# A change to a kernel

A Trainium2 kernel in Tile. Each change is traced through the code before it is run; then its result is given, and at the end why.

## The inputs

From the reference program:

~~~python
kernel_name = 'mk_macaron_d2_jaxref_r8_5292e3'
~~~

The reference program's inputs, by name, type and shape:

~~~text
L0_attn_x: float32 [2, 512, 512]
L0_attn_norm_w: float32 [512]
L0_attn_in_proj_w: float32 [18560, 512]
L0_attn_conv_w: float32 [10240, 4]
L0_attn_conv_b: float32 [10240]
L0_attn_dt_bias: float32 [128]
L0_attn_A_log: float32 [128]
L0_attn_Dp: float32 [128]
L0_attn_gnorm_w: float32 [8192]
L0_attn_out_proj_w: float32 [512, 8192]
L0_ffn_w1: int32 [5504, 64]
L0_ffn_s1: float32 [11008]
L0_ffn_w2: int32 [5504, 64]
L0_ffn_s2: float32 [11008]
L0_ffn_w3: int32 [5504, 64]
L0_ffn_s3: float32 [11008]
L1_attn_Wq: float32 [512, 512]
L1_attn_Wk: float32 [128, 512]
L1_attn_Wv: float32 [128, 512]
L1_attn_Wo: float32 [512, 512]
L1_ffn_Wq: float32 [64, 512]
L1_ffn_Wr: float32 [48, 64]
L1_ffn_aux_keys: float32 [128, 64]
L1_ffn_aux_values: float32 [128, 512]
L1_ffn_Wvd: float32 [32, 512]
L1_ffn_Wvu: float32 [512, 32]
L1_ffn_Wu1: float32 [128, 512]
L1_ffn_bu1: float32 [128]
L1_ffn_Wu2: float32 [1, 128]
L1_ffn_bu2: float32 [1]
L1_ffn_gate_w1: float32 []
L1_ffn_gate_bias: float32 []
L1_ffn_log_rel: float32 [128]
~~~

## The kernel

This version passes the check below. Parts that the changes do not touch are left out, as marked.

~~~python
from contextlib import ExitStack, contextmanager
import numpy as np
import concourse.bacc as bacc
import concourse.bass as bass
import concourse.tile as tile
from concourse import mybir
from concourse.bass_utils import run_bass_kernel_spmd as run_spmd
F32 = mybir.dt.float32
BF16 = mybir.dt.bfloat16
F32R = mybir.dt.float32r
I32 = mybir.dt.int32
AF = mybir.ActivationFunctionType
ALU = mybir.AluOpType
AX = mybir.AxisListType
P = 128
NB, S, D = 2, 512, 512
NT = NB * S // P
NC = S // P
# ... lines 19 to 24 left out
    tiles = [(k[4 * i : 4 * i + 4], [(n, 0, P)]) for n, k in enumerate(kinds) for i in range(2)]
# ... lines 26 to 49 left out
class Memory:
# ... lines 51 to 58 left out
        self.th, self.q, self.rq, self.at, self.wT = {}, {}, {}, {}, {}
# ... lines 60 to 84 left out
    def learn(self, b):
        nc, n, m = self.nc, self.n, self.m
        pz = self.k.ps("dd", [P, S], f"pmz{n}_{b}")
# ... lines 88 to 117 left out
    def query(self, b):
        nc, n, m = self.nc, self.n, self.m
        pq = self.k.ps("dd", [P, S], f"pmq{n}_{b}")
# ... lines 121 to 127 left out
    def route(self, b):
        nc, n, m, q = self.nc, self.n, self.m, self.q[b]
        pr = self.k.ps("dd", [P, S], f"pmr{n}_{b}")
# ... lines 131 to 137 left out
        ps = self.k.ps("y", [P, 2, NSLOT], f"psc{n}_{t}")
        nc.tensor.matmul(ps[:, 0, :], lhsT=self.rq[b][:, cs], rhs=m["rk"], start=True, stop=True)
        nc.tensor.matmul(ps[:, 1, :], lhsT=self.q[b][:, cs], rhs=m["m_keys"], start=True, stop=True)
        sc, at, rest = (
            self.pool.tile([P, NSLOT], F32, tag=x, name=f"{x}{n}_{t}", bufs=1 + (x == "at"))
            for x in ("sc", "at", "rest")
        )
        for i, (dst, size) in enumerate(((sc, RDIM), (at, BOT))):
            nc.vector.scalar_tensor_tensor(
                out=dst, in0=ps[:, i, :], scalar=1.0 / float(np.sqrt(size)), in1=m["rel"],
                op0=ALU.mult, op1=ALU.add,
            )
        top = self.pool.tile([P, 8], F32, tag="top", name=f"top{n}_{t}", bufs=2)
        nc.vector.max(out=top, in_=sc)
        nc.vector.match_replace(out=rest, in_to_replace=top, in_values=sc, imm_value=-3e38)
        nc.vector.tensor_tensor(out=rest, in0=rest, in1=sc, op=ALU.is_equal)
        nc.vector.scalar_tensor_tensor(
            out=at, in0=rest, scalar=-BIG, in1=at, op0=ALU.mult, op1=ALU.add
        )
        nc.vector.tensor_reduce(out=top[:, 0:1], in_=at, axis=AX.X, op=ALU.max, negate=True)
        nc.scalar.activation(
            at, at, AF.Exp, bias=top[:, 0:1], accum_out=self.sums[:, t : t + 1]
        )
        self.at[t] = at
    def weight(self, b, c):
        nc, n = self.nc, self.n
        if c == 0:
            self.wT[b] = self.work("wT", f"mw{n}_{b}")
        pw = self.k.ps("dd", [P, P], f"pmw{n}_{b}_{c}")
        nc.tensor.transpose(pw, self.at.pop(b * NC + c), self.k.ident)
        nc.scalar.copy(self.wT[b][:, c * P : (c + 1) * P], pw)
    def gate(self, b):
        nc, m = self.nc, self.m
        bs = slice(b * NC, (b + 1) * NC)
        g, sums = self.g[:, bs], self.sums[:, bs]
        nc.vector.tensor_scalar(
            out=g, in0=g, scalar1=1.0, scalar2=1.25, op0=ALU.add, op1=ALU.mult
        )
        nc.vector.tensor_tensor(out=g, in0=g, in1=self.u[:, bs], op=ALU.add)
        for one, two, op0, op1 in (
            (0.0, 5.0, ALU.max, ALU.min),
            (0.5, 1.0 / 1.5, ALU.subtract, ALU.mult),
            (0.0, 1.0, ALU.max, ALU.min),
        ):
            nc.vector.tensor_scalar(out=g, in0=g, scalar1=one, scalar2=two, op0=op0, op1=op1)
        nc.scalar.activation(g, g, AF.Tanh, bias=m["sc"][:, 2:3], scale=m["sc"][:, 1:2])
        nc.vector.reciprocal(sums, sums)
        nc.vector.tensor_scalar(
            out=g, in0=g, scalar1=1.0, scalar2=0.5, op0=ALU.add, op1=ALU.mult
        )
        nc.vector.scalar_tensor_tensor(
            out=g, in0=g, scalar=0.05, in1=g, op0=ALU.is_ge, op1=ALU.mult
        )
        nc.vector.scalar_tensor_tensor(
            out=g, in0=g, scalar=0.5, in1=sums, op0=ALU.mult, op1=ALU.mult
        )
    def add(self, t):
        nc = self.nc
        b, c = divmod(t, NC)
        po = self.k.ps("mm", [P, D], f"pmo{self.n}_{t}")
        nc.tensor.matmul(
            po, lhsT=self.wT[b][:, c * P : (c + 1) * P], rhs=self.m["slots"],
            start=True, stop=True,
        )
        x = self.k.x[t]
        nc.vector.scalar_tensor_tensor(
            out=x, in0=po, scalar=self.g[:, t : t + 1], in1=x, op0=ALU.mult, op1=ALU.add
        )
class Kernel:
    def __init__(self, tc, ctx, a, out):
        self.tc, self.nc, self.a, self.out = tc, tc.nc, a, out
        nc = self.nc
        self.const = ctx.enter_context(tc.tile_pool(name="const", bufs=1))
        self.xpool = ctx.enter_context(tc.tile_pool(name="xpool", bufs=1))
        self.dram = ctx.enter_context(
            tc.tile_pool(name="scratch", bufs=1, space=bass.MemoryType.DRAM)
        )
        masks = self.const.tile([P, 4, P], F32, name="masks")
        nc.sync.dma_start(out=masks, in_=a["masks"])
        self.ident = masks[:, 0, :]
        self.upper = masks[:, 1, :]
        self.below = masks[:, 2, :]
        self.ones = masks[:, 3, :]
        self.eps = self.const.tile([P, 2], F32, name="eps")
        nc.vector.memset(self.eps[:, 0:1], EPS)
        nc.vector.memset(self.eps[:, 1:2], 4.0 * EPS)
        self.npool = ctx.enter_context(tc.tile_pool(name="npool", bufs=1))
# ... lines 225 to 231 stand in the diff
            self.nc.sync.dma_start(out=self.x[t], in_=self.a["x"][t * P : (t + 1) * P, :])
    @contextmanager
    def ssm_const(self):
        with (
            self.tc.tile_pool(name="ssm_const", bufs=1) as pool,
            self.tc.tile_pool(name="early", bufs=1) as self.early,
        ):
            self.sc = pool
            self.small = pool.tile([P, 80 * 5 + 2 * NPT + KD], F32, name="small")
            self.later = pool.tile([P, S], F32, name="later")
            self.bias = pool.tile([P, 2, NH], F32, name="bias")
            yield
    @contextmanager
    def weights(self, name, w, w2):
        with (
            self.tc.tile_pool(name=f"w_{name}", bufs=w) as self.wpool,
            self.tc.tile_pool(name=f"w2_{name}", bufs=w2) as self.w2pool,
        ):
            yield
    @contextmanager
    def banks(self, name, **tags):
        with ExitStack() as ctx:
            self.psum = {
                tag: ctx.enter_context(
                    self.tc.tile_pool(name=f"{name}_{tag}", bufs=n, space=bass.MemoryType.PSUM)
                )
                for tag, n in tags.items()
            }
            yield
    def ps(self, tag, shape, name):
        if tag not in self.psum:
            tag = "s"
        return self.psum[tag].tile(shape, F32, tag=tag, name=name)
    def w(self, src, name):
        t = self.wpool.tile([P, KD, P], F32, tag="w", name=name)
        self.nc.sync.dma_start(out=t, in_=src)
        return t
    def w2(self, src, name):
        t = self.w2pool.tile([P, D], F32, tag="w2", name=name)
        self.nc.sync.dma_start(out=t, in_=src)
        return t
    def norm_parts(self, tag, each=None, gain=None, lazy=False):
        nc, pool = self.nc, self.npool
        mv = pool.tile([P, NT, 2], F32, tag="mv", name=f"mv_{tag}", bufs=2)
        rstd = pool.tile([P, NT], F32, tag="rstd", name=f"rstd_{tag}", bufs=2)
        new = lambda b: self.xpool.tile([P, KD, S], F32, tag=f"hT{b}", name=f"hT{b}_{tag}")
        hT = [None if lazy else new(b) for b in range(NB)]
        done = {}
        self.norm_values = mv, rstd
        def stats(t):
            st = pool.tile([P, 6], F32, tag="bnst", name=f"bnst_{tag}{t}", bufs=3)
            nc.vector.bn_stats(out=st, in_=self.x[t])
            nc.vector.bn_aggr(out=mv[:, t, :], in_=st)
        def root(t, to):
            nc.scalar.activation(
                rstd[:, t:to], mv[:, t:to, 1], AF.Sqrt, bias=self.eps[:, 0:1]
            )
        def centre(t):
            r = rstd[:, t : t + 1]
            h = pool.tile([P, D], F32, tag="h", name=f"h_{tag}{t}", bufs=3)
            nc.vector.tensor_scalar(
                out=h, in0=self.x[t], scalar1=mv[:, t, 0:1], scalar2=r,
                op0=ALU.subtract, op1=ALU.mult,
            )
            done[t] = h if each is None else each(t, h)
        def start(t):
            stats(t)
            root(t, t + 1)
            r = rstd[:, t : t + 1]
            nc.vector.reciprocal(r, r)
            centre(t)
        def over(t, to):
            nc.vector.reciprocal(rstd[:, t:to], rstd[:, t:to])
        self.norm_steps = stats, root, over, centre
        def turn(t, bank="tr"):
            h = done.pop(t)
            pt = self.ps(bank, [P, KD, P], f"hps_{tag}{t}")
            for k in range(KD):
                nc.tensor.transpose(pt[:, k, :], h[:, k * P : (k + 1) * P], self.ident)
            c = t % NC
# ... lines 312 to 316 left out
            else:
                nc.vector.tensor_tensor(
                    out=dst, in0=pt, in1=gain.unsqueeze(2).to_broadcast([P, KD, P]), op=ALU.mult
# ... lines 320 to 377 left out
        hT, _, turn = self.norm_parts(f"f{n}")
        return hT, self.norm_steps, turn
    def ffn(self, n, then=None, during=None):
# ... lines 381 to 441 left out
        def begin(ht):
            w1, w3, s, u = ws[ht]
            g = act[ht]
            x, r2, r7 = st[ht] = tuple(
                self.ps(tag, [P, S], f"f{tag}{n}_{ht}") for tag in ("mm", "dd", "y")
# ... lines 447 to 475 left out
        with tc.tile_pool(name=f"ffn{n}", bufs=2) as pool, self.in_order():
# ... lines 477 to 488 left out
            hT, steps, turn = self.normed or self.ffn_norm(n)
            stats, root, over, centre = steps
            self.normed = None
# ... lines 492 to 505 left out
            p0 = banks(0, "mm" if first else "y", "dd" if first else "y")
# ... lines 507 to 527 left out
            p1 = banks(1, "mm", "dd")
# ... lines 529 to 578 left out
    def ssm(self, hT, start, turn):
        tc, nc = self.tc, self.nc
        self.hT, self.start, self.turn = hT, start, turn
        with ExitStack() as ctx:
            self.sp = ctx.enter_context(tc.tile_pool(name="ssm", bufs=1))
            ctx.enter_context(self.banks("psum_s", tr=1, po=4, dd=1, mm=1, y=1))
# ... lines 585 to 613 left out
    def dt_z(self, b):
# ... lines 615 to 623 left out
        nc.vector.tensor_tensor(
            out=z[:, bs, :], in0=pz, in1=self.bias[:, 0:1, :].to_broadcast([P, NC, NH]), op=ALU.add
# ... lines 626 to 653 left out
    def a_dt(self, b):
# ... lines 655 to 661 left out
        nc.vector.scalar_tensor_tensor(
            out=e, in0=dt, scalar=-1.0, in1=self.bias[:, 1:2, :].to_broadcast([P, NC, NH]),
# ... lines 664 to 688 left out
    def ssm_setup(self, t, ht, hT):
        nc = self.nc
        if (t, ht) == (NC + 1, 1):
# ... lines 692 to 708 left out
            self.group_b(0, 0, late, "dd")
            self.group_c(0, 0, late, "dd")
# ... lines 711 to 721 left out
        elif (t, ht) == (NC + 3, 4):
            self.decay(0, "whole", "y")
            self.decay(0, "dt_end", "dd")
# ... lines 725 to 794 left out
    def group_cb(self, g, b, tag="tr"):
# ... lines 796 to 803 left out
        nc.vector.tensor_tensor(
            out=sh["CB"], in0=pc, in1=self.upper.unsqueeze(1).to_broadcast([P, NC, P]),
# ... lines 806 to 822 left out
    def times_c(self, cur):
# ... lines 824 to 828 left out
        self.nc.gpsimd.tensor_tensor(
            out=cur.Cs, in0=sh["CT"][:, P:].unsqueeze(1).to_broadcast([P, 2, S - P]),
# ... lines 831 to 840 left out
    def period(self, n):
        nc, sp, a = self.nc, self.sp, self.a
        at = lambda i: self.steps[i] if 0 <= i < len(self.steps) else None
        cur, p1, p2 = at(n), at(n - 1), at(n - 2)
        late = []
        if p1 is not None:
# ... lines 847 to 852 left out
            nc.vector.tensor_tensor(
                out=hc.rearrange(split, h=2), in0=p1.pt.rearrange(split, h=2),
                in1=dt.unsqueeze(3).to_broadcast([P, NC, 2, HP]), op=ALU.mult,
# ... lines 856 to 865 left out
        if cur is not None:
# ... lines 867 to 870 left out
            p = self.project(self.gw[OT_HID + cur.ct], b, f"cp_h{cur.n}", "dd")
# ... lines 872 to 892 left out
        if n == len(self.steps):
            self.gather(p2)
            hT, (stats, root, over, centre), turn = self.normed
# ... lines 896 to 1015 left out
        elif n == len(self.steps) + 1:
            self.normed[2](2, "dd")
            self.normed[2](3, "mm")
        elif n >= len(self.steps) - NC:
            if n == len(self.steps) - NC:
                self.normed = self.ffn_norm(1)
            self.normed[1][0](n - len(self.steps) + NC)
# ... lines 1023 to 1067 left out
        m["slots"] = pool.tile([P, D], F32, name="m_slots")
        nc.scalar.copy(m["slots"], p)
    def memory(self, n, then=None):
        nc, m = self.nc, self.m
        with self.tc.tile_pool(name=f"mem{n}", bufs=1) as pool:
# ... lines 1073 to 1099 left out
            for b in range(NB):
# ... lines 1101 to 1137 left out
                for c in range(NC):
                    t = b * NC + c
                    cs = slice(c * P, (c + 1) * P)
                    ps = self.ps("dd", [P, 2, NSLOT], f"psc{n}_{t}")
                    nc.tensor.matmul(ps[:, 0, :], lhsT=rq[:, cs], rhs=m["rk"], start=True, stop=True)
                    nc.tensor.matmul(
                        ps[:, 1, :], lhsT=q[:, cs], rhs=m["m_keys"], start=True, stop=True
                    )
                    sc, at = (
                        pool.tile([P, NSLOT], F32, tag=f"{x}", name=f"{x}{n}_{t}", bufs=2)
                        for x in ("sc", "at")
                    )
                    for i, (dst, size) in enumerate(((sc, RDIM), (at, BOT))):
                        nc.vector.scalar_tensor_tensor(
                            out=dst, in0=ps[:, i, :], scalar=1.0 / float(np.sqrt(size)),
                            in1=m["rel"], op0=ALU.mult, op1=ALU.add,
                        )
                    top = pool.tile([P, 8], F32, tag="top", name=f"top{n}_{t}", bufs=2)
                    rest = pool.tile([P, NSLOT], F32, tag="rest", name=f"rest{n}_{t}", bufs=2)
                    nc.vector.max(out=top, in_=sc)
                    nc.vector.match_replace(
                        out=rest, in_to_replace=top, in_values=sc, imm_value=-3e38
                    )
                    nc.vector.tensor_tensor(out=rest, in0=rest, in1=sc, op=ALU.is_equal)
                    nc.vector.scalar_tensor_tensor(
                        out=at, in0=rest, scalar=-BIG, in1=at, op0=ALU.mult, op1=ALU.add
                    )
                    nc.vector.tensor_reduce(
                        out=top[:, 0:1], in_=at, axis=AX.X, op=ALU.max, negate=True
                    )
                    nc.scalar.activation(
                        at, at, AF.Exp, bias=top[:, 0:1], accum_out=sums[:, t : t + 1]
                    )
                    nc.tensor.transpose(pw[:, c, :], at, self.ident)
                w = pool.tile([P, NC, P], F32, tag="wT", name=f"wT{n}_{b}", bufs=2)
                nc.scalar.copy(w, pw)
                wT.append(w)
            g = pool.tile([P, NT], F32, name=f"gate{n}")
            nc.scalar.activation(g, learned, AF.Tanh, bias=m["sc"][:, 0:1], scale=0.25)
            nc.vector.tensor_scalar(
                out=g, in0=g, scalar1=1.0, scalar2=1.25, op0=ALU.add, op1=ALU.mult
            )
            nc.vector.tensor_tensor(out=g, in0=g, in1=u, op=ALU.add)
            for one, two, op0, op1 in (
                (0.0, 5.0, ALU.max, ALU.min),
                (0.5, 1.0 / 1.5, ALU.subtract, ALU.mult),
                (0.0, 1.0, ALU.max, ALU.min),
            ):
                nc.vector.tensor_scalar(
                    out=g, in0=g, scalar1=one, scalar2=two, op0=op0, op1=op1
                )
            nc.scalar.activation(
                g, g, AF.Tanh, bias=m["sc"][:, 2:3], scale=m["sc"][:, 1:2]
            )
            nc.vector.tensor_scalar(
                out=g, in0=g, scalar1=1.0, scalar2=0.5, op0=ALU.add, op1=ALU.mult
            )
            nc.vector.scalar_tensor_tensor(
                out=g, in0=g, scalar=0.05, in1=g, op0=ALU.is_ge, op1=ALU.mult
            )
            nc.vector.reciprocal(sums, sums)
            nc.vector.scalar_tensor_tensor(
                out=g, in0=g, scalar=0.5, in1=sums, op0=ALU.mult, op1=ALU.mult
            )
            with self.in_order():
                if then is not None:
                    hT, _, turn = then()
                    stats, root, over, centre = self.norm_steps
                for t in range(NT):
                    b, c = divmod(t, NC)
                    po = self.ps("mm", [P, D], f"pmo{n}_{t}")
                    nc.tensor.matmul(
                        po, lhsT=wT[b][:, c, :], rhs=m["slots"], start=True, stop=True
                    )
                    nc.vector.scalar_tensor_tensor(
                        out=self.x[t], in0=po, scalar=g[:, t : t + 1], in1=self.x[t],
                        op0=ALU.mult, op1=ALU.add,
                    )
                    if then is None:
                        continue
                    stats(t)
                    if t % NC == NC - 1:
# ... lines 1220 to 1225 stand in the diff
                            centre(one)
                        for one in range(1, NC):
                            turn(one)
                if then is not None:
                    over(NC, NT)
                    for t in range(NC, NT - 1):
                        centre(t)
                    return hT, turn, centre
    def begin_last(self, pool):
        pairs = {}
        def work(tag, name):
            if tag == "wT":
                return pool.tile([P, S], F32, name=name)
            if self.tail is not None:
                return self.tail.tile([P, S], F32, name=name)
            if tag in ("acc", "q"):
                pair = self.ap.tile([P, 2, S], F32, tag="r2", name=name, bufs=2)
                pairs["th" if tag == "acc" else "rq"] = pair[:, 1, :]
                return pair[:, 0, :]
            return pairs.pop(tag)
        self.last, self.tail = Memory(self, 1, pool, work), None
    def end_last(self):
        m = self.last
        stats, root, over, centre = m.steps
        with self.in_order():
            for t in range(NC, NT):
                stats(t)
            root(NC, NT)
# ... lines 1254 to 1259 stand in the diff
        m.gelu(1)
        m.query(1)
        m.route(1)
        m.learned(1)
        m.gate(0)
        for c in range(NC):
            m.score(1, c)
            m.weight(1, c)
        for t in range(NC):
            m.add(t)
        m.gate(1)
        for t in range(NC, NT):
            m.add(t)
    def attention_setup(self, pool):
        nc, a = self.nc, self.a
        self.wv = self.w(a["a_wv"], "a_wv")
        self.ws = {t: self.w(a["a_wqk"][t], f"a_wqk{t}") for t in (4, 0, 1, 2, 3)}
        self.rope = pool.tile([P, 4, S], F32, name="rope")
        nc.sync.dma_start(out=self.rope, in_=a["rope"])
        self.future = pool.tile([P, S], F32, name="future")
        nc.sync.dma_start(out=self.future, in_=a["a_future"])
        self.spread = pool.tile([P, 7, P], F32R, name="spread")
        self.pick = pool.tile([P, 8, P], F32R, name="pick")
        nc.gpsimd.dma_start(out=self.spread, in_=a["a_spread"])
        nc.gpsimd.dma_start(out=self.pick, in_=a["a_pick"])
        self.awo = [self.w2(a["a_wo"][k], f"a_wo{k}") for k in range(KD)]
        self.mask = pool.tile([P, 2, P], BF16, name="mask")
        nc.gpsimd.tensor_copy(self.mask[:, 0, :], self.ident)
        nc.gpsimd.tensor_scalar(
            out=self.mask[:, 1, :], in0=self.below, scalar1=-BIG, scalar2=None, op0=ALU.mult
        )
        self.V = [pool.tile([P, NC, AKV, 32], F32, name=f"V{b}") for b in range(NB)]
        for v in self.V:
            nc.gpsimd.memset(v, 0.0)
            nc.gpsimd.memset(v[:, :, :, HD : HD + 1], 1.0)
        self.tops = [pool.tile([P, 4, 32], F32, name=f"top{i}") for i in range(NC)]
        for top in self.tops:
            nc.gpsimd.memset(top, 0.0)
    def attention(self, hT, *norm):
        self.hT = hT
        with self.tc.tile_pool(name="attn", bufs=1) as pool:
            self.ap = pool
            self.q2 = [pool.tile([P, NB, S], F32R, name=f"q2_{t}") for t in range(8)]
            self.k2 = [
                [pool.tile([P, NB, S], F32R, name=f"k2_{t}{i}") for i in range(2)]
                for t in range(2)
            ]
            self.mT, self.O = {}, {}
            with self.in_order():
                self.attend(*norm)
    def attend(self, turn, centre):
        units = [(0, 3), (2, 3), (0, 2), (0, 0, 1), (2, 2), (2, 0, 1)]
        self.st, self.wt, self.oT = {}, {}, {}
        first = [(0, u) for u in (4, 0, 1, 2, 3)]
        ahead = list(units)
# ... lines 1315 to 1320 stand in the diff
                self.rotated(*first[n - 2])
            p = self.ps("pq", [P, S], f"pqk_{n}") if n < len(first) else None
            rot = self.ps("pq", [P, S], f"prot_{n}") if 0 < n <= len(first) else None
            for half in range(2):
                if n < len(first):
                    self.qk(*first[n], half, p)
                if n > 3:
                    measure()
                if n < NC and half:
                    turn(NC + n, "mx")
            if n == 0:
                centre(NT - 1)
            if n == 1:
                self.project_values(0)
            if 0 < n <= len(first):
                self.rotate(*first[n - 1], rot)
            if n > 1:
                b, u = first[n - 2]
                tags = ("mx", "mx", "av", "s") if u == 4 else ("av", "s")
                for i, tag in enumerate(tags):
                    self.spread_out(b, u, i, tag)
        measure(len(ahead))
        self.turn_maxima(0, 0)
        jobs = {}
        def job(n, j, f, *args):
            jobs.setdefault((n, j), []).append((f, args))
        for t, u in ((0, 4), (2, 0), (4, 1), (6, 2), (8, 3)):
            job(t, 1, self.qk, 1, u, 0)
            job(t, 2, self.qk, 1, u, 1)
            job(t, 3, self.rotate, 1, u)
            job(t + 1, 0, self.rotated, 1, u)
            for i in range(4 if u == 4 else 2):
                n, j = divmod(4 * t + 5 + i, 4)
                job(n, j, self.spread_out, 1, u, i, "s")
        job(3, 3, self.project_values, 1)
        m = self.last
        stats, root, over, centre = m.steps
        def at(n, f, *args):
            job(*divmod(n, NC), f, *args)
        for c in range(NC):
            at(37 + 2 * c, self.out_turn, 0, c, 0, KD)
            at(38 + 2 * c, self.out_product, 0, c, 0, KD, "s")
            at(38 + 2 * c, stats, c)
            at(46 + c, centre, c)
            at(47 + c, m.turn, c)
            at(56 + 2 * c - (c == 3), m.score, 0, c)
            at(57 + 2 * c - (c == 3), m.weight, 0, c)
        at(45, root, 0, NC)
        jobs[divmod(46, NC)].insert(0, (over, (0, NC)))
        for n, f in ((51, m.learn), (52, m.query), (53, m.gelu), (54, m.route), (55, m.learned)):
            at(n, f, 0)
        for c in range(NC):
            for j, f, *tag in ((1, self.out_turn), (2, self.out_product, "mx")):
                n, j = divmod(4 * 14 + j + c, 4)
                job(n, j, f, 1, c, 0, KD - 1, *tag)
        tiles = [(b, t) for b in range(NB) for t in range(8)]
        steps = [(b, t, j) for b, t in tiles for j in range(NC)]
        order = {
            0: (units[0], "weigh", "weights", "normalise", units[1]),
            1: ("weights", units[2], "weigh", units[3]),
            2: ("weights", units[4], "weigh", units[5]),
            3: ("weights", "weigh"),
        }
        for n, (b, t, j) in enumerate(steps):
# ... lines 1385 to 1390 stand in the diff
                        self.weigh(*steps[n - 1])
                elif one == "normalise":
                    if n:
                        self.normalise(*tiles[n // NC - 1])
                elif to:
                    self.maxima(*to, *one)
            for f, args in jobs.get((n // NC, j), ()):
                f(*args)
            if j == NC - 1 and to:
                self.turn_maxima(*to)
        self.weigh(*steps[-1])
        self.normalise(*tiles[-1])
        k = KD - 1
        pt = self.ps("s", [P, NC, P], "pot_last")
        oT = self.ap.tile([P, NC, P], F32, tag="oT", name="oT_last", bufs=3)
        for c in range(NC):
            o = self.O[1][:, c].rearrange("p t d -> p (t d)")
            self.nc.tensor.transpose(pt[:, c, :], o[:, k * P :], self.ident)
# ... lines 1409 to 1414 stand in the diff
    def qk(self, b, u, half, p=None):
        nc, pool = self.nc, self.ap
        if half == 0:
            self.st[b, u] = {"p": self.ps("s", [P, S], f"pqk{u}_{b}") if p is None else p}
        st = self.st[b, u]
        ks = range(2 * half, 2 * half + 2)
        for k in ks:
            nc.tensor.matmul(
                st["p"], lhsT=self.ws[u][:, k, :], rhs=self.hT[b][:, k, :],
                start=k == 0, stop=k == KD - 1,
            )
        if half == 0:
            return
        hi, lo = (
            pool.tile([P, S], F32R, tag=x, name=f"{x}{u}_{b}", bufs=2) for x in ("hi", "lo")
        )
        self.parts(hi, lo, st["p"])
        f = 0 if u < 4 else 2
        r = pool.tile([P, 2, S], F32, tag="r2", name=f"r{u}_{b}", bufs=2)
        nc.vector.tensor_tensor(
            out=r[:, 0, :], in0=st["p"], in1=self.rope[:, f, :], op=ALU.mult
        )
        st["parts"], st["r"] = (hi, lo), r
    def rotate(self, b, u, p=None):
        nc = self.nc
        st = self.st[b, u]
        p = self.ps("s", [P, S], f"prot{u}_{b}") if p is None else p
        for i, x in enumerate(st["parts"]):
            nc.tensor.matmul(p, lhsT=self.spread[:, 0, :], rhs=x, start=i == 0, stop=i == 1)
        f = 0 if u < 4 else 2
        r = st["r"]
        nc.vector.tensor_tensor(out=r[:, 1, :], in0=p, in1=self.rope[:, f + 1, :], op=ALU.mult)
        nc.gpsimd.tensor_tensor(out=r[:, 0, :], in0=r[:, 0, :], in1=r[:, 1, :], op=ALU.add)
    def rotated(self, b, u):
        nc, pool = self.nc, self.ap
        st = self.st[b, u]
        r = st["r"]
        hi, lo = (
            pool.tile([P, S], F32R, tag="r" + x, name=f"r{x}{u}_{b}", bufs=2)
            for x in ("hi", "lo")
        )
        nc.scalar.copy(hi, r[:, 0, :])
        nc.gpsimd.tensor_tensor(out=lo, in0=r[:, 0, :], in1=hi, op=ALU.subtract)
        st["rparts"] = hi, lo
    def spread_out(self, b, u, n, tag):
        nc = self.nc
        parts = self.st[b, u]["rparts"]
        pd = self.ps(tag, [P, S], f"pd{u}_{b}_{n}")
        if u < 4:
            for i, x in enumerate(parts):
                nc.tensor.matmul(
                    pd, lhsT=self.spread[:, 1 + 2 * n + i, :], rhs=x, start=i == 0, stop=i == 1
                )
            nc.scalar.copy(self.q2[2 * u + n][:, b, :], pd)
            return
        half, i = divmod(n, 2)
        nc.tensor.matmul(pd, lhsT=self.spread[:, 5 + half, :], rhs=parts[i], start=True, stop=True)
        (nc.scalar.copy if i else nc.vector.tensor_copy)(self.k2[half][i][:, b, :], pd)
    def project_values(self, b):
        nc = self.nc
        pv = self.ps("s", [P, NC, AKV, HD], f"pv{b}")
        for c in range(NC):
            for k in range(KD):
                nc.tensor.matmul(
                    pv[:, c], lhsT=self.hT[b][:, k, c * P : (c + 1) * P], rhs=self.wv[:, k, :],
                    start=k == 0, stop=k == KD - 1,
                )
        nc.scalar.copy(self.V[b][:, :, :, :HD], pv)
    def maxima(self, b, t, first, *tiles):
        nc = self.nc
        ps = [self.ps("mx", [P, S], f"s{b}_{t}_{tiles[0]}_{first + y}") for y in range(2)]
        at, o = {}, 0
        for i in tiles:
            at[i] = slice(o, o + (i + 1) * P)
            o += (i + 1) * P
        for i in tiles:
            for y in range(2):
                rows = slice(32 * (first + y), 32 * (first + y) + 32)
                nc.tensor.matmul(
                    ps[y][:, at[i]], lhsT=self.q2[t][rows, b, i * P : (i + 1) * P],
# ... lines 1495 to 1516 left out
    def weights_of(self, b, t, j):
# ... lines 1518 to 1520 left out
        ps = [self.ps("pq", [P, 2, S], f"w{b}_{t}_{j}_{x}") for x in range(2)]
        for s in range(4):
            nc.tensor.matmul(
                ps[s // 2][:, s % 2, :P], lhsT=self.mask[:, 0, :], rhs=self.mask[:, 1, :],
# ... lines 1525 to 1557 left out
    def normalise(self, b, t):
# ... lines 1559 to 1569 left out
        nc.vector.tensor_tensor(
            out=self.O[b][:, :, t, :].rearrange("p c (s d) -> p c s d", d=HD),
            in0=pt[:, :, :, :HD],
            in1=r.unsqueeze(3).to_broadcast([P, NC, 4, HD]), op=ALU.mult,
# ... lines 1574 to 1595 left out
def body(tc, a, out):
    with ExitStack() as ctx:
        k = Kernel(tc, ctx, a, out)
        four = {"tr": 2, "mm": 2, "dd": 2, "y": 2}
# ... lines 1600 to 1605 left out
        with k.banks("psum_e", dd=2, y=2, tr=2, mm=2):
# ... lines 1607 to 1727 left out
~~~

## The check

Each version is built for the chip and then run in the instruction-level simulator with its race detector on. The run must end, and the outputs must be finite and agree with the reference within bounds. A version can fail by a data race, a semaphore race, a deadlock, NaN or inf, wrong values, a read of memory that it has not written, or a refusal by the build. The simulator fills memory that was never written with NaN and refuses most reads of bytes that still belong to an earlier tile. Tile gives a tile its slot at its first write; tiles of one tag take their slots in the order in which the code first writes them, while other ready work may be reordered; a deadlock over slots is found when the kernel is built.

## Change 1, to the kernel above

~~~diff
--- before.py
+++ after.py
@@ -225,7 +225,7 @@
         self.x = [
             self.xpool.tile([P, D], F32, name=f"x{t}", tag=f"x{t}") for t in range(NT)
         ]
-        self.normed = None
+        self.normed, self.ups = None, 0
         self.load(0)
     def load(self, b):
         for t in range(b * NC, (b + 1) * NC):
@@ -1220,6 +1220,7 @@
                         root(t + 1 - NC, t + 1)
                     if t == NC:
                         over(0, NC)
+                        self.keep_up(6, "dd")
                         for one in range(NC):
                             if one == NC - 1:
                                 turn(0)
@@ -1254,6 +1255,7 @@
             over(NC, NT)
             for t in range(NC, NT):
                 centre(t)
+                self.keep_up(2 if t > NC else 8, "y")
                 m.turn(t)
         m.spread()
         m.learn(1)
@@ -1315,6 +1317,7 @@
         def measure(n=1):
             for one in ahead[:n]:
                 self.maxima(0, 0, *one)
+                self.keep_up(2)
             del ahead[:n]
         for n in range(len(first) + 2):
             if n > 1:
@@ -1385,6 +1388,7 @@
             to = tiles[n // NC + 1] if n // NC + 1 < len(tiles) else None
             for one in order[j]:
                 if one == "weights":
+                    self.keep_up(1)
                     self.weights_of(b, t, j)
                 elif one == "weigh":
                     if n:
@@ -1409,6 +1413,14 @@
         self.nc.scalar.copy(oT, pt)
         for c in range(NC):
             self.out_product(1, c, k, KD, "mx", {k: oT[:, c, :]})
+    def keep_up(self, n, tag="s"):
+        p = self.ps(tag, [P, NC, P], f"up{self.ups}")
+        self.ups += 1
+        for _ in range(n):
+            self.nc.tensor.matmul(
+                p, lhsT=self.mask[:, 0, :],
+                rhs=self.mask[:, 1:2, :].to_broadcast([P, NC, P]), start=True, stop=True,
+            )
     def parts(self, hi, lo, x):
         self.nc.scalar.copy(hi, x)
         self.nc.vector.tensor_tensor(out=lo, in0=x, in1=hi, op=ALU.subtract)
~~~

### Trace

1. Hunks in order.
 - Init: adds the counter `self.ups = 0`.
 - `memory`: `keep_up(6, "dd")` after `over(0, NC)` at t == NC.
 - `end_last`: `keep_up(8 or 2, "y")` before each `m.turn(t)`, t = 4..7.
 - `measure`: `keep_up(2)` after each `maxima`, default tag "s".
 - Step loop of `attend`: `keep_up(1)`, tag "s", before each `weights_of`.
 - New `keep_up`: one PSUM tile [P, 4, 128] F32, n matmuls from `self.mask`, no reader.

2. Operands of `keep_up`. The lhsT is `self.mask[:, 0, :]`, BF16 [128,128]. The rhs is `self.mask[:, 1:2, :]` broadcast to [128,4,128], a zero step on a free dimension with the partition still on dim 0. The output is 4*128*4 = 2048 bytes per partition, one bank and 512 columns. The Trainium skill's PSUM page sets the limit of one matmul at one 2 KiB bank, so the size is legal. The same two mask slices already feed the matmul in `weights_of`. Each matmul has `start=True`, so it overwrites its own bank and its zero region is that bank only; no other accumulation group is cleared, since two live tiles do not share a bank. The repeated writes come from one engine on the same row tile, and land in issue order. The operands close as legal.

3. Values. Nothing reads `p`, so no output can change through it. The mask is finite as far as it is used already: identity and `-BIG` times `below`. No wrong value and no NaN arises from this tile.

4. Does `self.mask` exist at each call? It is written in `attention_setup`: `nc.gpsimd.tensor_copy(self.mask[:, 0, :], self.ident)` and the `tensor_scalar` for row 1. In `attend` it is already in use, so the two "s" calls there are covered. For `memory` and `end_last` the order of calls and the life of the pool passed to `attention_setup` stand in the left-out lines of `body`. This stays open and the verdict does not rest on it.

5. Tag "dd" in `memory`. The loop over b with `psc` in "dd" is finished in code order; the `pmo` tiles use "mm". At t == 4 a "dd" tile is written six times and left. No "dd" tile printed there is half-built across the call. Nothing holds its slot for a later instruction, so the slot comes free from earlier readers.

6. Tag "y" in `end_last`. The calls precede `m.turn(t)`, whose bank tag is hidden, but the printed `turn` writes its tile and evacuates it within one call. `score` takes "y" only later. No partly built "y" tile is visible across the call.

7. Tag "s" in `measure`. It runs between the halves of `qk(*first[n], half, p)`, but there p is given from "pq": `p = self.ps("pq", ...)`. The "s" tiles of `spread_out` are written and copied within one call. So `keep_up(2)` falls between complete "s" tiles. The three remaining units of `measure(len(ahead))` are likewise sequential.

8. Tag "s" in the step loop: is any "s" tile open when `keep_up(1)` asks for one? The jobs say `job(t, 1, self.qk, 1, u, 0)` and `job(t, 2, self.qk, 1, u, 1)`. These calls pass no p, so half 0 runs `self.ps("s", [P, S], f"pqk{u}_{b}") if p is None else p`, writes k = 0, 1 with `start=k == 0`, and returns. Half 1 writes k = 2, 3 and only then reads st["p"] in `parts` and the rope multiply. The tile is therefore open from the jobs at j = 1 to the jobs at j = 2 of the same tile.

9. First trips.
 - n = 0 (j = 0): order[0] is `units[0], "weigh", "weights", "normalise", units[1]`; `keep_up(1)` takes "s", its two matmul operands are ready, and it releases.
 - n = 1 (j = 1): "weights" gives `keep_up(1)`, then jobs (0, 1) run `qk(1, 4, 0)`, which takes "s" and leaves it open.
 - n = 2 (j = 2): order[2] begins with "weights", so `keep_up(1)` requests another "s" tile. Only after the whole order loop do jobs (0, 2) run `qk(1, 4, 1)`.
 The new tile thus sits exactly inside the open interval. A middle trip repeats it: t = 4, u = 1, n = 17 opens and n = 18 asks. The last is t = 8, n = 33 and 34. At n = 63 no such job stands.

10. Does "s" have a second slot? The `banks` call for attention is left out, so the count is inferred from demand. `maxima` opens two "mx" tiles of one bank each: 2 banks. `weights_of` opens two "pq" tiles [P, 2, S] F32, 4096 bytes or 2 banks each, and fills both in `for s in range(4)` through `ps[s // 2]`: 4 banks if both live together, as four heads written to four separate banks suggests. "av" needs at least 1. Of 8 banks that leaves 8 - 2 - 4 - 1 = 1 for "s". With a second "s" slot the interval would hold, but then "pq" could have only one slot. The printed jobs support one slot: no other printed "s" job falls between (t, 1) and (t, 2); the spreads fall at 4t+5 onward, the rotation at (t, 3), values at (3, 3).

11. Could the scheduler go round it? The `keep_up` tile gets its slot at its first write, and the only "s" slot is free only when `pqk4_1` is released, which needs half 1's matmuls and their readers. Those matmuls are on TensorE, later in the code. Other ready work may be reordered in general, but `attention` wraps all of `attend` in `with self.in_order():`. Its body is left out; its name and use indicate that each engine keeps code order. Under it, the keep_up matmul waits on its slot and half 1 waits behind keep_up: a cycle. Without it half 1 could be pulled ahead.

12. The later jobs: `learn`, `query`, `route`, `score` fall back to "s" through `if tag not in self.psum: tag = "s"`. The learned work of `Memory` is partly left out; whether such a tile spans a "weights" step cannot be seen. It does not come before n = 2.

13. Weighing. Race, values and operand legality close. The open items include the life of `self.mask` at the two outer calls and the slot count of "s". The earliest strong fault is the keep_up tile at n = 2 between the two halves of `qk(1, 4, ...)`, which with one "s" slot and in-order issue closes a slot cycle that the build would find. The forecast is a deadlock.

Verdict before the run: it deadlocks (chance of passing: 20 in 100).

### Result

The version deadlocked.

~~~text
DeadlockException: Deadlock detected!
Tile up9_15257 (needed by I-15258, InstMatmult from kernel.py::1420) is waiting for a slot of tag 's' of pool 'psum_b_s' (bufs=1); all of that tag's slots are held by pqk4_1_15254.
If the tiles on a line above must be live at the same time, raise bufs= for their tag or give some of them another tag.
  line 1736, in kernel: with tile.TileContext(nc) as tc:
~~~

## Trying a fix

Steps 8 to 11 found it: `up9` is the `keep_up(1)` of n = 2, `pqk4_1` holds the slot, and bufs=1 confirms step 10. The repair needs a tag never left open there; "pq" qualifies, as `weights_of` requests it immediately afterwards.

~~~diff
--- before.py
+++ after.py
@@ -1389,5 +1389,5 @@
             for one in order[j]:
                 if one == "weights":
-                    self.keep_up(1)
+                    self.keep_up(1, "pq")
                     self.weights_of(b, t, j)
                 elif one == "weigh":
~~~

At most two "pq" slots fit beside the other tags. The filler asks for the slot that `w..._0` took at this point; `w..._0` then needs what `w..._1` needed, and `w..._1` follows the filler, which has no reader. No new cycle closes, and no bank is added. The "s" calls in `measure` fall between complete tiles. The remaining risk is the mask's life in `end_last` and the "y" calls there, where the banks are left out. Chance of passing: 85 in 100.

The patched version passed the check.

The run confirms that no slot cycle remains in the build and that the outputs hold in the simulator; the patched version was not run on a chip. The patch cures the fault and keeps every filler matmul. A filler in "pq" waits for readers of earlier weight tiles, which one in "s" need not do. The forecast's two "pq" slots are inferred, since the `banks` call is left out.

## Why change 1 failed

The rule that decides is that a tile keeps its slot until its last use, whether a read or a write, so a request for a full tag cannot be met by a release that is ordered behind that request. The message supplies the full tag; that `self.in_order()` keeps code order is likely, its body being left out. Before the change no printed "s" request fell between the halves of `qk`: `weights_of` uses "pq" and `maxima` uses "mx".

On a chip. The build stops while the instructions are being ordered, so no program exists and nothing reaches a chip.

The trace in hindsight. Steps 8 to 11 decided it.

Step 7 is false in "The three remaining units of `measure(len(ahead))`": n = 4, 5 and 6 each call `measure()` twice, which uses all six units, so none remains.

Step 10 inferred the slot count around the left-out `banks` call, and the message confirms it. Step 11's reading of `in_order` rested on left-out lines; the deadlock agrees with it. Step 4 left the mask's life open, and step 6 the hidden bank tag. The patched version keeps those calls and passes, which settles them for the check. Step 12's doubt about later "s" tiles does not arise in the patched version, whose step loop adds no "s" request.

To carry over. When a change adds a tile request on a shared tag, list each tile of that tag that is first written before the request and has a use that the schedule keeps behind it, and compare their number plus one with the tag's `bufs`.
